# A change to a kernel

A Trainium2 kernel in Tile for eight cores. Each change is traced through the code before it is run; then its result is given, and at the end why.

## The inputs

From the reference program:

~~~python
kernel_name = 'mk_xattn_ffn_d1_seqx_r4_45e52d'
~~~

The reference program's inputs, by name, type and shape, before any split over the cores:

~~~text
x: bfloat16 [16, 112, 1024]
ctx_4096: bfloat16 [16, 375, 1024]
L0_xattn_wq: bfloat16 [1024, 1024]
L0_xattn_wk: bfloat16 [256, 1024]
L0_xattn_wv: bfloat16 [256, 1024]
L0_xattn_wo: bfloat16 [1024, 1024]
L0_xattn_ln_w: bfloat16 [1024]
L0_ffn_weight: bfloat16 [1024, 1024]
L0_ffn_bias: bfloat16 [1024]
L0_ffn_gate_w: bfloat16 [8, 1024]
L0_ffn_in_channel_scale: bfloat16 [8, 1024]
L0_ffn_out_channel_scale: bfloat16 [8, 1024]
~~~

## The kernel

This version passes the check below.

~~~python
import concourse.bass as bass
import concourse.tile as tile
from concourse import mybir
from concourse.masks import make_identity
BF = mybir.dt.bfloat16
F32 = mybir.dt.float32
ACT = mybir.ActivationFunctionType
ALU = mybir.AluOpType
AX = mybir.AxisListType
R8 = ("core_a", "core_b", "hbm")
def input_shard_spec():
    return {
        "x": (R8, None, None),
        "ctx_4096": (R8, None, None),
    }
def kernel(tc, ins, outs):
    nc = tc.nc
    out = outs[0]
    NB, Q, S, D = 2, 112, 375, 1024
    KT, ST = 8, 3
    SK = 125
    SCALE = 1.0 / (32.0 ** 0.5)
    x_d, c_d = ins["x"], ins["ctx_4096"]
    from contextlib import ExitStack
    with ExitStack() as es:
        sb = es.enter_context(tc.sbuf_pool(name="sb", bufs=1))
        wk = es.enter_context(tc.sbuf_pool(name="wk", bufs=2))
        rb_p = es.enter_context(tc.sbuf_pool(name="rb", bufs=1))
        pa = es.enter_context(tc.psum_pool(name="pa", bufs=2))
        ps = es.enter_context(tc.psum_pool(name="ps", bufs=3))
        es.enter_context(tc.manual_schedule(engines={mybir.EngineType.PE, mybir.EngineType.Activation, mybir.EngineType.DVE}))
        cflat = c_d.rearrange("b s d -> (b s) d")
        SP = 384
        COFF = [0, NB * S - SP]
        CSH = [0, S - (NB * S - SP)]
        cT = [sb.tile([128, KT, SP], BF, name=f"cT{b}") for b in range(NB)]
        wkT = sb.tile([128, KT, 256], BF, name="wkT")
        wvT = sb.tile([128, KT, 256], BF, name="wvT")
        wqN_t = rb_p.tile([128, 2, KT, 512], BF, tag="A", name="wqN")
        wqT_t = rb_p.tile([128, 2, KT, 512], BF, tag="B", name="wqT")
        woT = [sb.tile([128, KT, 512], BF, name=f"woT{h}") for h in range(2)]
        wfT = [sb.tile([128, KT, 512], BF, name=f"wfT{h}") for h in range(2)]
        x_sb = sb.tile([Q, NB, D], BF, name="x_sb")
        lnr = sb.tile([KT, 128], BF, name="lnr")
        gw = sb.tile([8, D], BF, name="gw")
        ics = sb.tile([8, D], BF, name="ics")
        ocs = sb.tile([8, D], BF, name="ocs")
        bias = sb.tile([Q, D], BF, name="bias")
        def ldT(eng, dst, src):
            eng.dma_start_transpose(out=dst, in_=src)
        wq_d, wk_d = ins["L0_xattn_wq"], ins["L0_xattn_wk"]
        ldT(nc.sync, wkT[:, 0:4, :], wk_d[:, 0:512])
        ldT(nc.sync, cT[0][:, 0:4, :], cflat[COFF[0]:COFF[0] + SP, 0:512])
        ldT(nc.sync, wkT[:, 4:8, :], wk_d[:, 512:1024])
        nc.sync.dma_start(out=x_sb[:], in_=x_d.rearrange("b q d -> q b d"))
        ldT(nc.sync, cT[0][:, 4:8, :], cflat[COFF[0]:COFF[0] + SP, 512:1024])
        ldT(nc.sync, wvT[:], ins["L0_xattn_wv"][:, :])
        for h in range(2):
            for c in range(2):
                ldT(nc.sync, wqN_t[:, h, c * 4:c * 4 + 4, :], wq_d[h * 512:h * 512 + 512, c * 512:c * 512 + 512])
        ldT(nc.sync, cT[1][:], cflat[COFF[1]:COFF[1] + SP, :])
        for h in range(2):
            ldT(nc.sync, wfT[h][:], ins["L0_ffn_weight"][h * 512:(h + 1) * 512, :])
        for h in range(2):
            ldT(nc.sync, woT[h][:], ins["L0_xattn_wo"][h * 512:(h + 1) * 512, :])
        junk = sb.tile([128, 512], BF, name="junk")
        nc.vector.memset(junk[:], 0.0)
        ones = sb.tile([128, 32], BF, name="ones")
        nc.vector.memset(ones[:], 1.0)
        ident = sb.tile([128, 128], BF, name="ident")
        make_identity(nc, ident[:])
        nc.gpsimd.dma_start(out=lnr[:], in_=ins["L0_xattn_ln_w"].rearrange("(k p) -> k p", p=128))
        for late in (gw, ics, ocs, bias):
            nc.gpsimd.tensor_copy(late[0:1, 0:1], wqN_t[0:1, 1, 3, 0:1])
        nc.gpsimd.dma_start(out=gw[:], in_=ins["L0_ffn_gate_w"][:, :])
        nc.gpsimd.dma_start(out=ics[:], in_=ins["L0_ffn_in_channel_scale"][:, :])
        nc.gpsimd.dma_start(out=ocs[:], in_=ins["L0_ffn_out_channel_scale"][:, :])
        nc.gpsimd.dma_start(out=bias[:], in_=ins["L0_ffn_bias"][:].unsqueeze(0).to_broadcast([Q, D]))
        nc.scalar.preload_act_table_set("natural_log_exp_and_others")
        def warm(n, cols=512):
            pw = ps.tile([128, 512], F32, tag="sc", name="pw")
            for _ in range(n):
                nc.tensor.matmul(pw[:, :cols], lhsT=junk[:, 0:128], rhs=junk[:, :cols], start=True, stop=True)
        kT = sb.tile([128, 2, NB, S], BF, name="kT")
        v_sb = sb.tile([SK, NB * ST, 256], BF, name="v_sb")
        xnT = sb.tile([128, KT, NB, Q], BF, name="xnT")
        qT = sb.tile([128, 2, NB, 4, Q], BF, name="qT")
        attnT = sb.tile([128, NB, 8, Q], BF, name="attnT")
        gwT = sb.tile([128, KT, 8], BF, name="gwT")
        lnwf = sb.tile([128, KT], F32, name="lnwf")
        mine = [sb.tile([Q, D], BF, name=f"mine{b}") for b in range(NB)]
        def kmm(pk, b, gh, ks):
            for k in ks:
                nc.tensor.matmul(pk[:], lhsT=wkT[:, k, gh * 128:(gh + 1) * 128], rhs=cT[b][:, k, CSH[b]:CSH[b] + S],
                                 start=(k == 0), stop=(k == KT - 1))
        def kproj(b, gh):
            pk = pa.tile([128, S], F32, tag="pa")
            kmm(pk, b, gh, range(KT))
            nc.vector.tensor_copy(kT[:, gh, b, :], pk[:])
        def vproj(b, t, eng=None):
            c0 = CSH[b] + t * SK
            pv_ = pa.tile([SK, 256], F32, tag="pa")
            for k in range(KT):
                nc.tensor.matmul(pv_[:], lhsT=cT[b][:, k, c0:c0 + SK], rhs=wvT[:, k, :],
                                 start=(k == 0), stop=(k == KT - 1))
            if eng == "a":
                nc.scalar.copy(v_sb[:, b * ST + t, :], pv_[:])
            else:
                nc.vector.tensor_copy(v_sb[:, b * ST + t, :], pv_[:])
        def mean_rstd(srcs, mul, eps):
            st = wk.tile([Q, 2, 6], F32, tag="st")
            for h in range(2):
                nc.vector.bn_stats(st[:, h, :], srcs[h])
            mv = wk.tile([Q, 2], F32, tag="mv")
            nc.vector.bn_aggr(mv[:], st[:].rearrange("p a b -> p (a b)"))
            rs = wk.tile([Q, 1], F32, tag="rs")
            nc.vector.tensor_scalar(rs[:], mv[:, 1:2], mul, eps, ALU.mult, ALU.add)
            nc.scalar.activation(rs[:], rs[:], ACT.Ln)
            nc.scalar.activation(rs[:], rs[:], ACT.Exp, scale=-0.5)
            return mv, rs
        def xstats():
            mv = wk.tile([Q, NB, 2], F32, tag="mvx")
            for b in range(NB):
                st_ = wk.tile([Q, 2, 6], F32, tag="st")
                for h in range(2):
                    nc.vector.bn_stats(st_[:, h, :], x_sb[:, b, h * 512:(h + 1) * 512])
                nc.vector.bn_aggr(mv[:, b, :], st_[:].rearrange("p a b -> p (a b)"))
            rs = wk.tile([Q, NB], F32, tag="rsx")
            nc.vector.tensor_scalar(rs[:], mv[:, :, 1], 1.0 + 1e-5, 1e-10, ALU.mult, ALU.add)
            nc.scalar.activation(rs[:], rs[:], ACT.Ln)
            nc.scalar.activation(rs[:], rs[:], ACT.Exp, scale=-0.5)
            return mv, rs
        def xnorm(b, mv, rs):
            xn = wk.tile([Q, D], BF, tag="xn")
            nc.vector.tensor_scalar(xn[:], x_sb[:, b, :], mv[:, b, 0:1], rs[:, b:b + 1], ALU.subtract, ALU.mult)
            return xn
        def xtr(b, xn):
            pt = pa.tile([128, KT, 128], BF, tag="pa")
            for k in range(KT):
                nc.tensor.transpose(pt[:, k, :Q], xn[:, k * 128:(k + 1) * 128], ident[:Q, :Q])
            if b == 1:
                nc.scalar.copy(xnT[:, :, b, :], pt[:, :, :Q])
            else:
                nc.vector.tensor_copy(xnT[:, :, b, :], pt[:, :, :Q])
        def permute(gh, k, eng):
            o = wqT_t[:, gh, k, :].rearrange("p (r g d) -> p g r d", r=4, g=4)
            i = wqN_t[:, gh, k, :].rearrange("p (g r d) -> p g r d", r=4, g=4)
            if eng == "a":
                nc.scalar.activation(o, i, ACT.Copy, scale=lnwf[:, k:k + 1])
            else:
                nc.vector.tensor_scalar(o, i, lnwf[:, k:k + 1], None, ALU.mult)
        def qmm(dst, gh, r, ks):
            for k in ks:
                nc.tensor.matmul(dst, lhsT=wqT_t[:, gh, k, r * 128:r * 128 + 128], rhs=xnT[:, k],
                                 start=(k == 0), stop=(k == KT - 1))
        def qproj1(gh, r):
            pq = pa.tile([128, NB, Q], F32, tag="pa")
            qmm(pq[:], gh, r, range(KT))
            nc.vector.tensor_copy(qT[:, gh, :, r, :], pq[:])
        eTs = {}
        def score(b, gh, t):
            if (b, gh) not in eTs:
                eTs[b, gh] = wk.tile([SK, ST, 4, 4, Q], BF, tag="eT", name=f"eT{b}{gh}")
            eT = eTs[b, gh]
            scs = [ps.tile([SK, 2, 512], F32, tag="sc", name="sc") for _ in range(2)]
            for g in range(4):
                pr = slice(g * 32, g * 32 + 32)
                nc.tensor.matmul(scs[g // 2][:, g % 2, :4 * Q], lhsT=kT[pr, gh, b, t * SK:(t + 1) * SK],
                                 rhs=qT[pr, gh, b].rearrange("p r q -> p (r q)"), start=True, stop=True)
            for g2 in range(2):
                nc.scalar.activation(eT[:, t, g2 * 2:g2 * 2 + 2].rearrange("p g r q -> p g (r q)"),
                                     scs[g2][:, :, :4 * Q], ACT.Exp, scale=SCALE)
        def pv(b, gh, g2, late=False):
            eT = eTs[b, gh]
            if late:
                po = ps.tile([128, 2, 2 * Q], F32, tag="sc", name="po")
            else:
                po = pa.tile([128, 2, 2 * Q], F32, tag="pa", name="po")
            for t in range(ST):
                for r in range(4):
                    pr = slice(r * 32, r * 32 + 32)
                    nc.tensor.matmul(po[pr, 1, :], lhsT=ones[:SK, :], rhs=eT[:, t, 2 * g2:2 * g2 + 2, r, :],
                                     start=(t == 0), stop=(t == ST - 1), tile_position=(0, r * 32))
            for g in (2 * g2, 2 * g2 + 1):
                for t in range(ST):
                    for r in range(4):
                        pr = slice(r * 32, r * 32 + 32)
                        vc = (gh * 4 + g) * 32
                        nc.tensor.matmul(po[pr, 0, (g % 2) * Q:(g % 2 + 1) * Q], lhsT=v_sb[:, b * ST + t, vc:vc + 32], rhs=eT[:, t, g, r, :],
                                         start=(t == 0), stop=(t == ST - 1), tile_position=(0, r * 32))
            pos[b, gh, g2] = po
        pos = {}
        fbs = {}
        chk = sb.tile([128, 8], F32, name="chk")
        rrs = sb.tile([128, 8, 2 * Q], F32, name="rrs")
        fin_cnt = sb.tile([128, 2 * Q], BF, name="fin_cnt")
        nc.vector.memset(fin_cnt[:], 0.0)
        flag = sb.tile([1, 1], mybir.dt.int32, name="flag")
        def guard_flag():
            good = wk.tile([128, 8], BF, tag="good", name="good")
            nc.vector.tensor_scalar(good[:], chk[:], 1e15, None, ALU.is_lt)
            pc = ps.tile([1, 8 + 2 * Q], F32, tag="sc", name="pc")
            nc.tensor.matmul(pc[:, 0:8], lhsT=ones[:, 0:1], rhs=good[:], start=True, stop=True)
            nc.tensor.matmul(pc[:, 8:], lhsT=ones[:, 0:1], rhs=fin_cnt[:], start=True, stop=True)
            cnt = wk.tile([1, 1], F32, tag="cnt", name="cnt")
            nc.vector.tensor_reduce(cnt[:], pc[:], AX.X, ALU.add)
            nc.vector.tensor_scalar(flag[:], cnt[:], 8 * 128 * (1 + 2 * Q) - 0.5, None, ALU.is_lt)
        def exact_attention():
            an = fbs["an"].rearrange("q (a g r d) -> q a g r d", a=2, g=4, r=4)
            kv = v_sb[:].rearrange("p (b t) (h c) -> p b t h c", b=NB, h=2)
            with tc.For_i(0, NB, 1) as b:
                bs = bass.ds(b, 1)
                with tc.For_i(0, 2, 1) as gh:
                    hs = bass.ds(gh, 1)
                    ks = fbs["ks"]
                    nc.vector.tensor_copy(ks[:, :S], kT[:, hs, bs, :].rearrange("p a b s -> p (a b s)"))
                    with tc.For_i(0, 4, 1) as r:
                        rs = bass.ds(r, 1)
                        qs = fbs["qs"]
                        nc.vector.tensor_copy(qs[:], qT[:, hs, bs, rs, :].rearrange("p a b c q -> p (a b c q)"))
                        for g in range(4):
                            pr = slice(g * 32, g * 32 + 32)
                            sc = ps.tile([Q, 512], F32, tag="sc", name="sc")
                            nc.tensor.matmul(sc[:, :S], lhsT=qs[pr, :], rhs=ks[pr, :S], start=True, stop=True)
                            nm = wk.tile([Q, 1], F32, tag="nm", name="nm")
                            nc.vector.tensor_reduce(nm[:], sc[:, :S], AX.X, ALU.max)
                            nc.vector.tensor_scalar(nm[:], nm[:], -SCALE, None, ALU.mult)
                            p = fbs["p"]
                            sm = wk.tile([Q, 1], F32, tag="sm", name="sm")
                            nc.scalar.activation(p[:, :S], sc[:, :S], ACT.Exp, bias=nm[:], scale=SCALE, accum_out=sm[:])
                            nc.vector.reciprocal(sm[:], sm[:])
                            nc.vector.tensor_scalar(p[:, :S], p[:, :S], sm[:], None, ALU.mult)
                            pt = ps.tile([SK, ST, 128], BF, tag="sc", name="pt")
                            for t in range(ST):
                                nc.tensor.transpose(pt[:, t, :Q], p[:, t * SK:(t + 1) * SK], ident[:Q, :Q])
                            pT = fbs["pT"].rearrange("s (t q) -> s t q", t=ST)
                            nc.vector.tensor_copy(pT[:], pt[:, :, :Q])
                            po = ps.tile([Q, 32], F32, tag="sc", name="po")
                            for t in range(ST):
                                nc.tensor.matmul(po[:], lhsT=pT[:, t, :], rhs=kv[:, bs, t, hs, g * 32:g * 32 + 32].rearrange("p a b c -> p (a b c)"),
                                                 start=(t == 0), stop=(t == ST - 1))
                            nc.vector.tensor_copy(an[:, hs, g, rs, :].rearrange("p a b c -> p (a b c)"), po[:])
                pt = ps.tile([128, KT, 128], BF, tag="sc", name="pt")
                af = fbs["an"]
                for k in range(KT):
                    nc.tensor.transpose(pt[:, k, :Q], af[:, k * 128:(k + 1) * 128], ident[:Q, :Q])
                nc.vector.tensor_copy(attnT[:, bs, :, :].rearrange("p a k q -> p (a k) q"), pt[:, :, :Q])
        def exact_redo():
            fa = wk.tile([128, ST * 16 * Q], BF, tag="eT", name="fa")
            fb = wk.tile([128, ST * 8 * Q], F32, tag="eT", name="fb")
            o = 0
            for nme, n, w in (("an", Q, D), ("ks", 128, S + 1), ("qs", 128, Q), ("p", Q, S + 1), ("pT", SK, ST * Q), ("xf", Q, D), ("xfT", 128, KT * Q)):
                fbs[nme] = fa[0:n, o:o + w]
                o += w
            fbs["x1b"] = fb[0:Q, D:2 * D]
            exact_attention()
            x1c = fb[0:Q, 0:D]
            keep = [dict(d) for d in st]
            for b in range(NB):
                for h in range(2):
                    pp = new_pp()
                    omm(pp, b, h, range(KT))
                    oadd(pp, x1c, b, h)
                    ln_st(b, x1c, h)
                ln_rs(b)
                ln_act(b)
                ln_xf(b, x1c)
                ffn_tr(b)
                if b == 0:
                    ffn_gate(b)
                    ffn_rt(b)
                    ffn_scale(b)
                    for h in range(2):
                        ffn_mm(b, h)
                        ffn_fin(b, h)
                else:
                    nc.vector.tensor_copy(keep[b]["xfT"][:], st[b]["xfT"][:])
                    nc.gpsimd.tensor_copy(keep[b]["x1b"][:], st[b]["x1b"][:])
            for b in range(NB):
                st[b].update(keep[b])
            fbs.clear()
        def pvn_act(b, gh, g2):
            po = pos[b, gh, g2]
            n = (b * 2 + gh) * 2 + g2
            rr = rrs[:, n, :]
            nc.scalar.activation(rr, po[:, 1, :], ACT.Ln)
            nc.scalar.activation(rr, rr, ACT.Exp, scale=-1.0, accum_out=chk[:, n:n + 1])
            g0 = gh * 4 + g2 * 2
            nc.vector.tensor_tensor(attnT[:, b, g0:g0 + 2, :].rearrange("p g q -> p (g q)"), po[:, 0, :], rr, ALU.mult)
        def guard_add(n):
            nc.vector.scalar_tensor_tensor(fin_cnt[:], rrs[:, n, :], 1e-15, fin_cnt[:], ALU.is_gt, ALU.add)
        def sign_act(h, k, n):
            nc.scalar.activation(wfT[h][:, k:k + n, :], wfT[h][:, k:k + n, :], ACT.Sign)
        def sign_cmp(eng, h, k, n):
            w = wfT[h][:, k:k + n, :]
            ng = wk.tile([128, n, 512], BF, tag="ng" + eng, name="ng")
            e = nc.vector if eng == "v" else nc.gpsimd
            e.tensor_scalar(ng[:], w, 0.0, None, ALU.is_lt)
            e.tensor_scalar(w, w, 0.0, None, ALU.is_gt)
            e.tensor_tensor(w, w, ng[:], ALU.subtract)
        def gates():
            pt = pa.tile([128, KT, 8], BF, tag="pa", name="pt")
            for k in range(KT):
                nc.tensor.transpose(pt[:, k, :], gw[:, k * 128:(k + 1) * 128], ident[:8, :8])
            nc.vector.tensor_copy(gwT[:], pt[:])
        def omm(pp, b, h, ts):
            for t in ts:
                nc.tensor.matmul(pp, lhsT=attnT[:, b, t, :], rhs=woT[h][:, t, :],
                                 start=(t == 0), stop=(t == KT - 1))
        def oadd(pp, x1, b, h):
            hs = slice(h * 512, h * 512 + 512)
            nc.vector.tensor_tensor(x1[:, hs], pp, x_sb[:, b, hs], ALU.add)
        def new_x1(b):
            return wk.tile([Q, D], F32, tag="x1", name=f"x1_{b}")
        def new_pp():
            return pa.tile([Q, 512], F32, tag="pa", name="pp")[:]
        st = [dict() for _ in range(NB)]
        def ln_st(b, x1, h):
            d = st[b]
            if h == 0:
                d["st"] = wk.tile([Q, 2, 6], F32, tag="st", name="st")
            nc.vector.bn_stats(d["st"][:, h, :], x1[:, h * 512:(h + 1) * 512])
        def ln_rs(b):
            d = st[b]
            d["mv"] = wk.tile([Q, 2], F32, tag="mv", name="mv")
            nc.vector.bn_aggr(d["mv"][:], d["st"][:].rearrange("p a b -> p (a b)"))
            d["rs"] = wk.tile([Q, 1], F32, tag="rs", name="rs")
            nc.vector.tensor_scalar(d["rs"][:], d["mv"][:, 1:2], 1.0, 1e-5, ALU.mult, ALU.add)
        def ln_act(b):
            d = st[b]
            nc.scalar.activation(d["rs"][:], d["rs"][:], ACT.Ln)
            nc.scalar.activation(d["rs"][:], d["rs"][:], ACT.Exp, scale=-0.5)
        def ln_xf(b, x1):
            d = st[b]
            d["xf"] = fbs["xf"] if fbs else wk.tile([Q, D], BF, tag="xf", name="xf")
            nc.vector.tensor_scalar(d["xf"][:], x1[:], d["mv"][:, 0:1], d["rs"][:], ALU.subtract, ALU.mult)
            d["x1b"] = fbs["x1b"] if fbs else wk.tile([Q, D], F32, tag="x1b", name="x1b")
            nc.gpsimd.tensor_tensor(d["x1b"][:], x1[:], bias[:], ALU.add)
        def ffn_tr(b):
            d = st[b]
            pt = ps.tile([128, KT, 128], BF, tag="sc", name="pt")
            for k in range(KT):
                nc.tensor.transpose(pt[:, k, :Q], d["xf"][:, k * 128:(k + 1) * 128], ident[:Q, :Q])
            d["xfT"] = fbs["xfT"].rearrange("p (k q) -> p k q", k=KT) if fbs else wk.tile([128, KT, Q], BF, tag="xfT", name="xfT")
            nc.vector.tensor_copy(d["xfT"][:], pt[:, :, :Q])
        def ffn_gate(b):
            d = st[b]
            pl = ps.tile([Q, 8], F32, tag="sc", name="pl")
            for k in range(KT):
                nc.tensor.matmul(pl[:], lhsT=d["xfT"][:, k, :], rhs=gwT[:, k, :], start=(k == 0), stop=(k == KT - 1))
            nm = wk.tile([Q, 1], F32, tag="nm", name="nm")
            nc.vector.tensor_reduce(nm[:], pl[:], AX.X, ALU.max, negate=True)
            sm = wk.tile([Q, 1], F32, tag="sm", name="sm")
            d["rb"] = wk.tile([Q, 8], BF, tag="rb", name="rb")
            nc.scalar.activation(d["rb"][:], pl[:], ACT.Exp, bias=nm[:], accum_out=sm[:])
            d["sm"] = sm
        def ffn_sum(b):
            d = st[b]
            sm = d["sm"]
            nc.vector.reciprocal(sm[:], sm[:])
            d["s2"] = wk.tile([Q, 1], F32, tag="s2", name="s2")
            nc.vector.tensor_tensor(d["s2"][:], sm[:], sm[:], ALU.mult)
        def ffn_rt(b):
            d = st[b]
            pt = ps.tile([8, Q], BF, tag="sc", name="ptr")
            nc.tensor.transpose(pt[:], d["rb"][:], ident[:Q, :Q])
            d["rT"] = wk.tile([8, Q], BF, tag="rT", name="rT")
            nc.vector.tensor_copy(d["rT"][:], pt[:])
            ffn_sum(b)
        def ffn_scale(b):
            d = st[b]
            d["gT"] = wk.tile([128, KT, Q], BF, tag="gT", name="gT")
            pi = ps.tile([128, 2, 512], F32, tag="sc", name="pi")
            for h in range(2):
                for k in range(4):
                    kk = h * 4 + k
                    nc.tensor.matmul(pi[:, h, k * Q:(k + 1) * Q], lhsT=ics[:, kk * 128:(kk + 1) * 128], rhs=d["rT"][:], start=True, stop=True)
                nc.vector.tensor_tensor(d["gT"][:, h * 4:h * 4 + 4, :].rearrange("p k q -> p (k q)"), pi[:, h, :4 * Q],
                                        d["xfT"][:, h * 4:h * 4 + 4, :].rearrange("p k q -> p (k q)"), ALU.mult)
            pz = ps.tile([Q, 2, 512], F32, tag="sc", name="pz")
            for h in range(2):
                nc.tensor.matmul(pz[:, h, :], lhsT=d["rT"][:], rhs=ocs[:, h * 512:(h + 1) * 512], start=True, stop=True)
            d["osc"] = wk.tile([Q, 2, 512], F32, tag="osc", name="osc")
            nc.scalar.activation(d["osc"][:], pz[:], ACT.Copy, scale=d["s2"][:])
        def ffn_mm(b, h, ks=range(KT)):
            d = st[b]
            hs = slice(h * 512, h * 512 + 512)
            if ks[0] == 0:
                d["py", h] = pa.tile([Q, 512], F32, tag="pa", name="py")
            py = d["py", h]
            for k in ks:
                nc.tensor.matmul(py[:], lhsT=d["gT"][:, k, :], rhs=wfT[h][:, k, :], start=(k == 0), stop=(k == KT - 1))
        def ffn_fin(b, h):
            d = st[b]
            hs = slice(h * 512, h * 512 + 512)
            py = d["py", h]
            ym = wk.tile([Q, 512], F32, tag="ym", name="ym")
            nc.vector.tensor_tensor(ym[:], py[:], d["osc"][:, h, :], ALU.mult)
            nc.vector.tensor_tensor(mine[b][:, hs], ym[:], d["x1b"][:, hs], ALU.add)
        every = [None, None]
        ov = out.rearrange("(r b) q d -> b q r d", b=NB)
        def gather(b):
            every[b] = rb_p.tile([Q, 8, D], BF, tag="AB"[b], name=f"every{b}")
            with tc.collective(replica_groups=[list(range(8))], shared_outs=[every[b][:]], sems=1) as cc:
                (recv,) = cc.sems
                inc = cc.remote_dma_broadcast_einops(every[b][:], mine[b][:], remote_sem=recv, repeat="R p f -> S p R f")
                cc.wait_inc(recv, inc, acquire=[every[b][:]])
            nc.sync.dma_start(out=ov[b], in_=every[b][:])
        warm(8)
        pks = [pa.tile([128, S], F32, tag="pa", name=f"pk{gh}") for gh in range(2)]
        for gh in range(2):
            kmm(pks[gh], 0, gh, range(0, 4))
        warm(10)
        mvx, rsx = xstats()
        for gh in range(2):
            kmm(pks[gh], 0, gh, range(4, 8))
            nc.vector.tensor_copy(kT[:, gh, 0, :], pks[gh][:])
        xn0 = xnorm(0, mvx, rsx)
        xn1 = xnorm(1, mvx, rsx)
        pt = pa.tile([128, KT], BF, tag="pa", name="ptl")
        nc.tensor.transpose(pt[:], lnr[:], ident[:KT, :KT])
        nc.vector.tensor_copy(lnwf[:], pt[:])
        warm(2)
        vproj(0, 0, "a")
        for k in range(2):
            permute(0, k, "v")
        xtr(0, xn0)
        xtr(1, xn1)
        vproj(0, 1, "a")
        for k in range(2, 4):
            permute(0, k, "v")
        pqs = [ps.tile([128, 2, 512], F32, tag="sc", name=f"pq{i}") for i in range(2)]
        for k in range(4):
            for r in range(4):
                qmm(pqs[r // 2][:, r % 2, :NB * Q], 0, r, [k])
        for k in range(4, KT):
            permute(0, k, "vavv"[k - 4])
        for r in range(4):
            for k in range(4, KT):
                qmm(pqs[r // 2][:, r % 2, :NB * Q], 0, r, [k])
        for k in range(4):
            permute(1, k, "a")
        for i in range(2):
            o = qT[:, 0, :, 2 * i:2 * i + 2, :].rearrange("p b r q -> p r b q")
            i_ = pqs[i][:, :, :NB * Q].rearrange("p r (b q) -> p r b q", b=NB)
            if i == 0:
                nc.vector.tensor_copy(o, i_)
            else:
                nc.scalar.copy(o, i_)
        x1s = [None, None]
        def o0(h):
            def f():
                if h == 0:
                    x1s[0] = new_x1(0)
                pp = new_pp()
                omm(pp, 0, h, range(KT))
                oadd(pp, x1s[0], 0, h)
                ln_st(0, x1s[0], h)
                if h == 1:
                    ln_rs(0)
            return f
        L = lambda f, *a: (lambda: f(*a))
        def perm1():
            for k in range(4, KT):
                permute(1, k, "v")
        def sg(eng, *ix):
            def f():
                for i in ix:
                    if eng == "a":
                        sign_act(i // 4, (i % 4) * 2, 2)
                    else:
                        sign_cmp(eng, i // 4, (i % 4) * 2, 2)
            return f
        def P(b, gh, g2):
            def f():
                pv(b, gh, g2)
                pvn_act(b, gh, g2)
            return f
        def lnx():
            ln_act(0)
            ln_xf(0, x1s[0])
        def G(n):
            return lambda: guard_add(n)
        fills = {
            0: [perm1, L(qproj1, 1, 0)], 1: [L(qproj1, 1, 1), L(qproj1, 1, 2)], 2: [L(qproj1, 1, 3), L(vproj, 0, 2)],
            3: [gates, L(kproj, 1, 0)], 4: [L(kproj, 1, 1), sg("v", 0), P(0, 0, 0), G(0), sg("g", 5, 6, 7)], 5: [P(0, 0, 1), G(1), L(vproj, 1, 0), sg("v", 1)],
            6: [L(vproj, 1, 1), P(0, 1, 0), G(2), sg("v", 2)], 7: [L(vproj, 1, 2), P(0, 1, 1), G(3), sg("v", 3)], 8: [o0(0), sg("v", 4)],
            9: [o0(1)], 10: [lnx, L(pv, 1, 0, 0)], 11: [L(pv, 1, 0, 1)],
        }
        for n in range(12):
            score(n // 6, (n // 3) % 2, n % 3)
            for f in fills.get(n, []):
                f()
        pvn_act(1, 0, 0)
        pvn_act(1, 0, 1)
        ffn_tr(0)
        warm(1)
        pv(1, 1, 0, True)
        pv(1, 1, 1, True)
        pvn_act(1, 1, 0)
        pvn_act(1, 1, 1)
        x1 = new_x1(1)
        pp2 = [new_pp(), new_pp()]
        for h in range(2):
            omm(pp2[h], 1, h, range(0, 4))
        ffn_gate(0)
        for h in range(2):
            omm(pp2[h], 1, h, range(4, 8))
            if h == 0:
                ffn_rt(0)
                for n in range(4, 8):
                    guard_add(n)
            oadd(pp2[h], x1, 1, h)
            ln_st(1, x1, h)
        ffn_scale(0)
        ln_rs(1)
        ln_act(1)
        ln_xf(1, x1)
        guard_flag()
        ffn_mm(0, 0)
        fv = nc.values_load(flag[0:1, 0:1], min_val=0, max_val=1)
        ffn_mm(0, 1, range(0, 4))
        ffn_tr(1)
        ffn_mm(0, 1, range(4, 8))
        for h in range(2):
            ffn_fin(0, h)
        with tc.If(fv > 0):
            exact_redo()
        gather(0)
        ffn_gate(1)
        warm(3)
        ffn_rt(1)
        warm(3)
        ffn_scale(1)
        for h in range(2):
            ffn_mm(1, h)
            ffn_fin(1, h)
        gather(1)
~~~

## The check

Each version is built for the chip and then run in the instruction-level simulator with its race detector on. The run must end, and the outputs must be finite and agree with the reference within bounds. A version can fail by a data race, a semaphore race, a deadlock, NaN or inf, wrong values, a read of memory that it has not written, or a refusal by the build. The simulator fills memory that was never written with NaN and refuses most reads of bytes that still belong to an earlier tile. Tile gives a tile its slot at its first write; tiles of one tag take their slots in the order in which the code first writes them, while other ready work may be reordered; a deadlock over slots is found when the kernel is built.

## Change 1, to the kernel above

~~~diff
--- before.py
+++ after.py
@@ -1,6 +1,7 @@
 import concourse.bass as bass
 import concourse.tile as tile
 from concourse import mybir
+from concourse.libnrt import PhysicalAddress, get_dma_mask_from_physical, logical_to_physical_core_id
 from concourse.masks import make_identity
 BF = mybir.dt.bfloat16
 F32 = mybir.dt.float32
@@ -88,7 +89,7 @@
         attnT = sb.tile([128, NB, 8, Q], BF, name="attnT")
         gwT = sb.tile([128, KT, 8], BF, name="gwT")
         lnwf = sb.tile([128, KT], F32, name="lnwf")
-        mine = [sb.tile([Q, D], BF, name=f"mine{b}") for b in range(NB)]
+        mine = [[sb.tile([Q, 512], BF, name=f"mine{b}{h}") for h in range(2)] for b in range(NB)]
         def kmm(pk, b, gh, ks):
             for k in ks:
                 nc.tensor.matmul(pk[:], lhsT=wkT[:, k, gh * 128:(gh + 1) * 128], rhs=cT[b][:, k, CSH[b]:CSH[b] + S],
@@ -265,17 +266,18 @@
                 ln_rs(b)
                 ln_act(b)
                 ln_xf(b, x1c)
-                ffn_tr(b)
                 if b == 0:
+                    ffn_tr(b)
                     ffn_gate(b)
                     ffn_rt(b)
                     ffn_scale(b)
-                    for h in range(2):
-                        ffn_mm(b, h)
-                        ffn_fin(b, h)
+                    nc.vector.tensor_copy(keep[b]["osc"][:], st[b]["osc"][:])
+                    for k in range(KT):
+                        nc.tensor.matmul(keep[b]["py", 0][:], lhsT=st[b]["gT"][:, k, :], rhs=wfT[0][:, k, :], start=(k == 0), stop=(k == KT - 1))
+                    nc.vector.tensor_copy(keep[b]["gT"][:], st[b]["gT"][:])
                 else:
-                    nc.vector.tensor_copy(keep[b]["xfT"][:], st[b]["xfT"][:])
-                    nc.gpsimd.tensor_copy(keep[b]["x1b"][:], st[b]["x1b"][:])
+                    nc.vector.tensor_copy(keep[b]["xf"][:], st[b]["xf"][:])
+                nc.gpsimd.tensor_copy(keep[b]["x1b"][:], st[b]["x1b"][:])
             for b in range(NB):
                 st[b].update(keep[b])
             fbs.clear()
@@ -313,6 +315,8 @@
         def new_x1(b):
             return wk.tile([Q, D], F32, tag="x1", name=f"x1_{b}")
         def new_pp():
+            if fbs:
+                return ps.tile([Q, 512], F32, tag="sc", name="pp")[:]
             return pa.tile([Q, 512], F32, tag="pa", name="pp")[:]
         st = [dict() for _ in range(NB)]
         def ln_st(b, x1, h):
@@ -375,6 +379,7 @@
                 for k in range(4):
                     kk = h * 4 + k
                     nc.tensor.matmul(pi[:, h, k * Q:(k + 1) * Q], lhsT=ics[:, kk * 128:(kk + 1) * 128], rhs=d["rT"][:], start=True, stop=True)
+            for h in range(2):
                 nc.vector.tensor_tensor(d["gT"][:, h * 4:h * 4 + 4, :].rearrange("p k q -> p (k q)"), pi[:, h, :4 * Q],
                                         d["xfT"][:, h * 4:h * 4 + 4, :].rearrange("p k q -> p (k q)"), ALU.mult)
             pz = ps.tile([Q, 2, 512], F32, tag="sc", name="pz")
@@ -396,16 +401,32 @@
             py = d["py", h]
             ym = wk.tile([Q, 512], F32, tag="ym", name="ym")
             nc.vector.tensor_tensor(ym[:], py[:], d["osc"][:, h, :], ALU.mult)
-            nc.vector.tensor_tensor(mine[b][:, hs], ym[:], d["x1b"][:, hs], ALU.add)
-        every = [None, None]
+            (nc.gpsimd if b == 0 else nc.vector).tensor_tensor(mine[b][h][:], ym[:], d["x1b"][:, hs], ALU.add)
         ov = out.rearrange("(r b) q d -> b q r d", b=NB)
-        def gather(b):
-            every[b] = rb_p.tile([Q, 8, D], BF, tag="AB"[b], name=f"every{b}")
-            with tc.collective(replica_groups=[list(range(8))], shared_outs=[every[b][:]], sems=1) as cc:
-                (recv,) = cc.sems
-                inc = cc.remote_dma_broadcast_einops(every[b][:], mine[b][:], remote_sem=recv, repeat="R p f -> S p R f")
-                cc.wait_inc(recv, inc, acquire=[every[b][:]])
-            nc.sync.dma_start(out=ov[b], in_=every[b][:])
+        def gather():
+            every = [[None, None], [None, None]]
+            for b in range(NB):
+                ev = rb_p.tile([Q, 2, 7, 512], BF, tag="AB"[b], name=f"every{b}")
+                for h in range(2):
+                    every[b][h] = ev[:, h]
+            pieces = [(b, h) for b in range(NB) for h in range(2)]
+            with tc.collective(replica_groups=[list(range(8))], shared_outs=[every[b][h] for b, h in pieces], sems=4) as cc:
+                for arm in tc.SwitchCoreId([mybir.EngineType.Pool], n=128):
+                    r = arm.logical % 8
+                    p0 = logical_to_physical_core_id(arm.logical - r)
+                    pa0 = PhysicalAddress.from_phys(p0)
+                    if r == 0:
+                        cc.wait_entry_barrier(synchronizes=[every[b][h] for b, h in pieces])
+                        for n, (b, h) in enumerate(pieces):
+                            cc.wait_inc(cc.sems[n], 3 * 16 + 4 * 8, acquire=[every[b][h]])
+                    else:
+                        m = get_dma_mask_from_physical(arm.pa.phys, p0)
+                        for n, (b, h) in enumerate(pieces):
+                            cc.remote_dma(every[b][h][:, r - 1, :], mine[b][h][:], remote_sem=cc.sems[n], pid=pa0.pnc, routing_id=pa0.rid, dma_engine_mask=m)
+            for b, h in pieces:
+                hs = slice(h * 512, h * 512 + 512)
+                nc.sync.dma_start(out=ov[b][:, 0, hs], in_=mine[b][h][:])
+                nc.sync.dma_start(out=ov[b][:, 1:8, hs], in_=every[b][h])
         warm(8)
         pks = [pa.tile([128, S], F32, tag="pa", name=f"pk{gh}") for gh in range(2)]
         for gh in range(2):
@@ -443,10 +464,7 @@
         for i in range(2):
             o = qT[:, 0, :, 2 * i:2 * i + 2, :].rearrange("p b r q -> p r b q")
             i_ = pqs[i][:, :, :NB * Q].rearrange("p r (b q) -> p r b q", b=NB)
-            if i == 0:
-                nc.vector.tensor_copy(o, i_)
-            else:
-                nc.scalar.copy(o, i_)
+            nc.vector.tensor_copy(o, i_)
         x1s = [None, None]
         def o0(h):
             def f():
@@ -482,57 +500,53 @@
         def G(n):
             return lambda: guard_add(n)
         fills = {
-            0: [perm1, L(qproj1, 1, 0)], 1: [L(qproj1, 1, 1), L(qproj1, 1, 2)], 2: [L(qproj1, 1, 3), L(vproj, 0, 2)],
-            3: [gates, L(kproj, 1, 0)], 4: [L(kproj, 1, 1), sg("v", 0), P(0, 0, 0), G(0), sg("g", 5, 6, 7)], 5: [P(0, 0, 1), G(1), L(vproj, 1, 0), sg("v", 1)],
-            6: [L(vproj, 1, 1), P(0, 1, 0), G(2), sg("v", 2)], 7: [L(vproj, 1, 2), P(0, 1, 1), G(3), sg("v", 3)], 8: [o0(0), sg("v", 4)],
-            9: [o0(1)], 10: [lnx, L(pv, 1, 0, 0)], 11: [L(pv, 1, 0, 1)],
+            0: [perm1, L(qproj1, 1, 0)], 1: [L(qproj1, 1, 1), L(qproj1, 1, 2)], 2: [L(qproj1, 1, 3)],
+            3: [L(vproj, 0, 2), L(kproj, 1, 0)], 4: [L(kproj, 1, 1), P(0, 0, 0), G(0), sg("g", 5, 6, 7)], 5: [L(vproj, 1, 0), sg("v", 0), P(0, 0, 1), G(1)],
+            6: [L(vproj, 1, 1), sg("v", 1), P(0, 1, 0), G(2)], 7: [L(vproj, 1, 2), sg("v", 2), P(0, 1, 1), G(3)], 8: [gates, o0(0), sg("v", 3)],
+            9: [o0(1)], 10: [lnx, L(pv, 1, 0, 0)], 11: [L(pv, 1, 0, 1), sg("v", 4)],
         }
         for n in range(12):
             score(n // 6, (n // 3) % 2, n % 3)
             for f in fills.get(n, []):
                 f()
         pvn_act(1, 0, 0)
+        ffn_tr(0)
         pvn_act(1, 0, 1)
-        ffn_tr(0)
-        warm(1)
         pv(1, 1, 0, True)
         pv(1, 1, 1, True)
+        ffn_gate(0)
         pvn_act(1, 1, 0)
         pvn_act(1, 1, 1)
         x1 = new_x1(1)
         pp2 = [new_pp(), new_pp()]
         for h in range(2):
             omm(pp2[h], 1, h, range(0, 4))
-        ffn_gate(0)
+        for n in range(4, 8):
+            guard_add(n)
         for h in range(2):
             omm(pp2[h], 1, h, range(4, 8))
-            if h == 0:
-                ffn_rt(0)
-                for n in range(4, 8):
-                    guard_add(n)
             oadd(pp2[h], x1, 1, h)
             ln_st(1, x1, h)
-        ffn_scale(0)
+        ffn_rt(0)
         ln_rs(1)
         ln_act(1)
+        ffn_scale(0)
         ln_xf(1, x1)
         guard_flag()
         ffn_mm(0, 0)
         fv = nc.values_load(flag[0:1, 0:1], min_val=0, max_val=1)
-        ffn_mm(0, 1, range(0, 4))
-        ffn_tr(1)
-        ffn_mm(0, 1, range(4, 8))
-        for h in range(2):
-            ffn_fin(0, h)
         with tc.If(fv > 0):
             exact_redo()
-        gather(0)
+        ffn_tr(1)
+        ffn_mm(0, 1, range(0, 4))
         ffn_gate(1)
-        warm(3)
+        ffn_mm(0, 1, range(4, 8))
+        ffn_fin(0, 0)
         ffn_rt(1)
-        warm(3)
+        warm(1)
         ffn_scale(1)
+        ffn_fin(0, 1)
         for h in range(2):
             ffn_mm(1, h)
             ffn_fin(1, h)
-        gather(1)
+        gather()
~~~

### Trace

1. Hunks in order.
- An import of physical-core helpers is added.
- `mine` becomes four [112,512] BF tiles, 2 x 2 x 1024 B, the same total as 2 x 2048 B.
- `exact_redo` rewrites `keep` osc, py0, gT and x1b for b=0, and xf and x1b for b=1.
- `new_pp` takes tag "sc" while `fbs` is non-empty.
- `ffn_scale` issues all eight `pi` matmuls before the two multiplies.
- `ffn_fin` does its last add on GpSimd for b=0.
- `gather` becomes one collective with four semaphores; cores 1 to 7 send to core 0.
- The second `pqs` evacuation moves to VectorE.
- `fills` and the tail are reordered, and the `If` sits before `ffn_tr(1)` and `ffn_mm(0,1)`.

2. Does the new `fills` order read anything before it is written? `vproj(0,2)` moves to trip 3, and its first reader is `P(0,0,0)` in trip 4. `gates` moves to trip 8, and `gwT` is first read by `ffn_gate(0)` after the loop. `kproj(1,0)` in trip 3 serves score 6; `kproj(1,1)` in trip 4 serves score 9. The eT tag has two slots: eT10 at score 6 needs eT00, whose readers end in trip 5, and eT11 at score 9 needs eT01, whose readers end in trip 7. The sign of chunk 4 (`h=1,k=0`) lands in trip 11, before `ffn_mm(0,1)` and the redo. Nothing is read early.

3. PSUM is 2 "pa" slots of one bank and 3 "sc" slots of two banks, which is all 8. Can the tail starve on "sc"? Score 11 takes a,b and ScalarE's Exp frees them. `ffn_tr(0)` takes c; the two late `po` tiles take a and b; `pl` takes c after the VectorE xfT copy, which precedes it. `pvn_act(1,1,*)` frees a and b. `ptr`, `pi`, `pz`, `pc` then go c,a,b,c, and `rT`'s copy precedes `pc`. PE, ScalarE and VectorE run in written order, and each release stands earlier than the claim. No cycle.

4. "pa" in the tail: the two `pv(1,0,*)` tiles are freed by `pvn_act(1,0,*)`, then `pp2` takes both, freed by `oadd`. `py00` takes one before the `If`, and `py01` the other after it. `ffn_mm(1,0)` needs `ffn_fin(0,0)` and `ffn_mm(1,1)` needs `ffn_fin(0,1)`; both are written earlier. Inside the redo `py00` is live, and `if fbs:` sends `pp` to "sc". It closes there.

5. osc has two slots. Could `ffn_scale(1)` want a third while osc0 waits for `ffn_fin(0,1)` written after it? osc0 holds one slot and the redo's osc the other. The redo's last reader is `tensor_copy(keep[b]["osc"][:], st[b]["osc"][:])` inside the `If`, so that slot is free when the third osc is first written. gT is simpler: `ffn_mm(0,1, range(4, 8))` comes before `ffn_scale(1)`.

6. Does the redo leave the later code with right tiles? After it, b=0 needs gT, osc, x1b and py0, and b=1 needs xf and x1b. All six are written: three copies and a k=0..7 matmul group with `start=(k == 0)` for b=0, a copy for b=1, and the x1b copy now stands after the `if/else` for both. `st[b].update(keep[b])` restores the names; `fbs.clear()` makes `ffn_tr(1)` allocate from wk. The fb-resident x1b of b=0 is copied before b=1 rewrites it, a dependency Tile tracks.

7. Reordered statistics: `guard_add(4..7)` follows both `pvn_act(1,1,*)`, so rrs columns 4 to 7 exist before `guard_flag`. `pi` uses two banks with h separate; 4*112 = 448 columns fit one bank. The GpSimd add takes `ym`, `x1b` and `mine`, all SBUF; the Trainium skill bars GpSimd only from PSUM. VectorE does the PSUM product first.

8. The collective's shapes: `every` is [112,2,7,512] BF, 14336 B, inside tag A or B at 2*8*512*2 = 16384 B. Their former tenants wqN and wqT have their last readers in permute and qproj. Sender r=1 writes row 0, r=4 row 3, r=7 row 6, with [112,512] on both sides. The output takes `ov[b][:, 0, hs]` from `mine` and rows 1:8 from `every`, so row r of core 0's output comes from core r.

9. Can the wait count be off or met early? Each piece has its own `cc.sems[n]`, so pieces cannot fill each other. Three peers at 16 and four at 8 give 48+32 = 80, which is `3 * 16 + 4 * 8`. This fits a die of four cores: three peers on core 0's die, four across, if the mask helper yields 16 and 8 engines. Its body is left out. 112 rows divide by 16 (7 each) and by 8 (14 each). The wait is on the full sum, the only value the Trainium skill's DMA page takes to mean all data landed.

10. Is core 0's `every` safe to overwrite when a peer sends? Only r == 0 calls `wait_entry_barrier`; senders call only `remote_dma`. `shared_outs` names the buffers to the collective, and whether `remote_dma` waits for the peer's readiness is in lines left out. In the earlier version the broadcast was called with no explicit entry barrier either, and the explicit call here serves the arm that sends nothing. No printed line shows an unordered write.

11. Cores 1 to 7 still run the last DMAs from `every`, which no peer fills there. Does that fail? Their rows 1:8 would be meaningless, while row 0 holds their own `mine`. `shared_outs` declares the tile on every core, but whether the simulator counts that as ownership, and whether outputs of cores other than 0 are compared, is not printed. This is the one real exposure: it would appear as a refused read of stale bytes or a bad output on those cores.

12. Weighing: slots, redo and reordering close on printed lines. The riskiest new access is the read of `every`; on core 0 it is closed by `cc.wait_inc(cc.sems[n], 3 * 16 + 4 * 8, acquire=[every[b][h]])`. The read on the other cores remains a possible fault, not a proven one. The forecast is a pass, with an unwritten read on cores 1 to 7 as the main alternative.

Verdict before the run: it passes the check (chance of passing: 66 in 100).

### Result

The version read memory that it had not written, or went out of bounds.

~~~text
concourse.bass_interp.WorkerFailure: Worker process crashed during simulation: 2 (exit code 1), 3 (exit code 1), 6 (exit code 1), 8 (exit code 1)
Worker 2 raised RuntimeError: Attempt to read data for sbuf tensor every0_1390 (id: 115) accessed memory that's potentially conflicting with
- wqN_115 (line 40, id: 10)
(The other workers' errors are in this exception's `raised`, and on stderr.)
~~~

## Why change 1 failed

Another version passed the same check. Against the failing version:

~~~diff
--- before.py
+++ after.py
@@ -403,12 +403,14 @@
             nc.vector.tensor_tensor(ym[:], py[:], d["osc"][:, h, :], ALU.mult)
             (nc.gpsimd if b == 0 else nc.vector).tensor_tensor(mine[b][h][:], ym[:], d["x1b"][:, hs], ALU.add)
         ov = out.rearrange("(r b) q d -> b q r d", b=NB)
+        every = [[None, None], [None, None]]
+        def clear_every():
+            for b in range(NB):
+                ev = rb_p.tile([Q, 2, 7, 256], F32, tag="AB"[b], name=f"every{b}")
+                nc.gpsimd.memset(ev[:].rearrange("p h r c -> p (h r c)"), 0.0)
+                for h in range(2):
+                    every[b][h] = ev[:, h].bitcast(BF)
         def gather():
-            every = [[None, None], [None, None]]
-            for b in range(NB):
-                ev = rb_p.tile([Q, 2, 7, 512], BF, tag="AB"[b], name=f"every{b}")
-                for h in range(2):
-                    every[b][h] = ev[:, h]
             pieces = [(b, h) for b in range(NB) for h in range(2)]
             with tc.collective(replica_groups=[list(range(8))], shared_outs=[every[b][h] for b, h in pieces], sems=4) as cc:
                 for arm in tc.SwitchCoreId([mybir.EngineType.Pool], n=128):
@@ -501,7 +503,7 @@
             return lambda: guard_add(n)
         fills = {
             0: [perm1, L(qproj1, 1, 0)], 1: [L(qproj1, 1, 1), L(qproj1, 1, 2)], 2: [L(qproj1, 1, 3)],
-            3: [L(vproj, 0, 2), L(kproj, 1, 0)], 4: [L(kproj, 1, 1), P(0, 0, 0), G(0), sg("g", 5, 6, 7)], 5: [L(vproj, 1, 0), sg("v", 0), P(0, 0, 1), G(1)],
+            3: [clear_every, L(vproj, 0, 2), L(kproj, 1, 0)], 4: [L(kproj, 1, 1), P(0, 0, 0), G(0), sg("g", 5, 6, 7)], 5: [L(vproj, 1, 0), sg("v", 0), P(0, 0, 1), G(1)],
             6: [L(vproj, 1, 1), sg("v", 1), P(0, 1, 0), G(2)], 7: [L(vproj, 1, 2), sg("v", 2), P(0, 1, 1), G(3)], 8: [gates, o0(0), sg("v", 3)],
             9: [o0(1)], 10: [lnx, L(pv, 1, 0, 0)], 11: [L(pv, 1, 0, 1), sg("v", 4)],
         }
~~~

In `gather`, the tile `rb_p.tile([Q, 2, 7, 512], BF, tag="AB"[b], ...)` takes over the bytes of `wqN` or `wqT`, and no instruction of the core itself writes it. Only the arms with `r != 0` send, and every send targets `pid=pa0.pnc`, the group's core 0. So on the other cores nothing, local or remote, ever fills `every`. Yet the final loop is outside the switch: `nc.sync.dma_start(out=ov[b][:, 1:8, hs], in_=every[b][h])` runs on every core. There it reads bytes that still belong to the earlier tenant, and the message names that pair: `every0` against `wqN`. The deciding rule, that such a read is refused, comes from the check's statement and the message.

The repair's `clear_every`, called in trip 3, gives each tile a local first write over all 2 x 7 x 256 F32 words, 14336 B per partition; gather then uses the BF view. That makes the read defined on every core. Rows 1:8 on the non-root cores become zeros rather than gathered results, so it initialises the bytes and delivers nothing more there.

On a chip the old read would return leftover weights into those cores' `out`. Core 0's rows are filled by the sends. Whether the other cores' `out` counts is not printed.

The trace in hindsight. Step 11 found the place but did not finish it. It said "whether the simulator counts that as ownership ... is not printed" and step 12 called the read "a possible fault, not a proven one". The check's own text gives the rule: most reads of bytes that still belong to an earlier tile are refused. Step 8 had already named the tenants, wqN and wqT, and `pid=pa0.pnc` shows that no write reaches cores 1 to 7. The run shows that `shared_outs` is a declaration, not a write. Step 12 should therefore have ranked this as the likely outcome, since no schedule supplies the missing write, and forecast a refused read.

Step 10 leaned on the earlier version's lack of an explicit barrier; that comparison closes nothing. It is not the reported fault, and the passing version keeps the same sends.

Step 12 said `wait_inc` closes core 0's read. That holds for core 0, since a dependent after the join waits for the largest count over the arms. On the other cores the join's padding makes the count complete but puts no data in `every`.

To carry over. When a broadcast to all cores becomes a gather to one, list for each non-root core who writes the receive tile before every read that stands outside the per-core switch. A `shared_outs` declaration or a satisfied wait is not a write.
